# A change to a kernel

A Trainium2 kernel in Tile for eight cores. Each change is traced through the code before it is run; then its result is given, and at the end why.

## The inputs

From the reference program:

~~~python
kernel_name = 'mk_flamingo_gated_d1_seqx_r4_44239e'
~~~

The reference program's inputs, by name, type and shape, before any split over the cores:

~~~text
x: bfloat16 [16, 128, 256]
ctx_1024: bfloat16 [16, 128, 256]
g_xattn: bfloat16 [1]
g_ffn: bfloat16 [1]
L0_ffn_router_w: bfloat16 [256, 8]
L0_ffn_w1: bfloat16 [8, 256, 1024]
L0_ffn_b1: bfloat16 [8, 1024]
L0_ffn_w2: bfloat16 [8, 1024, 256]
L0_ffn_b2: bfloat16 [8, 256]
~~~

## The kernel

This version passes the check below.

~~~python
import numpy as np
import ml_dtypes
import concourse.bass as bass
import concourse.tile as tile
from concourse import mybir
BF = mybir.dt.bfloat16
F32 = mybir.dt.float32
U32 = mybir.dt.uint32
ACTF = mybir.ActivationFunctionType
ALU = mybir.AluOpType
P = 128
D = 256
S = 128
NB = 2
E = 8
H = 1024
HC = 8
C = 96
BIG = 512.0
EPS = 1e-5
CORES = ("core_a", "core_b", "hbm")
def input_shard_spec():
    return {"x": (CORES, None, None), "ctx_1024": (CORES, None, None)}
def _tables():
    heads, hd = 16, 16
    half = hd // 2
    gam = 1.0 - np.exp(np.linspace(np.log(1.0 / 32.0), np.log(1.0 / 512.0), heads))
    base = (np.arange(0, hd, 2, dtype=np.float64) + 0.4 * hd) / (1.4 * hd)
    pos = np.arange(S, dtype=np.float64)
    scale = base[None, :] ** (pos / 512.0)[:, None]
    inv = 1.0 / 10000.0 ** (np.arange(half, dtype=np.float64) / half)
    ang = pos[:, None] * inv[None, :]
    sgn = np.tile(np.array([-1.0, 1.0]), half)
    dec = gam[None, :] ** (pos - 64.0)[:, None]
    out = []
    for down in (True, False):
        sc = 1.0 / scale if down else scale
        dc = 1.0 / dec if down else dec
        cos = np.repeat(np.cos(ang) * sc, 2, axis=-1)
        sin = np.repeat(np.sin(ang) * sc, 2, axis=-1) * sgn[None, :]
        out.append((dc[:, :, None] * cos[:, None, :]).reshape(S, D))
        out.append((dc[:, :, None] * sin[:, None, :]).reshape(S, D))
    return np.concatenate(out, axis=1)
def _bf(a):
    return np.ascontiguousarray(a.astype(np.float32)).astype(ml_dtypes.bfloat16)
def _consts():
    p = np.arange(P)
    cols = {}
    cols["ident"] = np.eye(P)
    ml = p % 64
    cols["causal"] = (ml[:, None] <= np.arange(64)[None, :]).astype(np.float64)
    cols["bdiag"] = (p[:, None] // 16 == p[None, :] // 16).astype(np.float64)
    cols["even"] = ((p // 16) % 2 == 0).astype(np.float64)[:, None]
    cols["odd"] = ((p // 16) % 2 == 1).astype(np.float64)[:, None]
    cols["tri"] = (p[:, None] < p[None, :]).astype(np.float64)
    cols["ones"] = np.ones((P, P))
    cols["iotac"] = np.tile(np.arange(C, dtype=np.float64)[None, :], (P, 1))
    cols["iota8"] = np.tile(np.arange(E, dtype=np.float64)[None, :], (P, 1))
    cols["iotap"] = p.astype(np.float64)[:, None]
    sel = np.zeros((P, E * C))
    for e in range(E):
        sel[e, e * C:(e + 1) * C] = 1.0
    cols["erow"] = sel
    off, pos = {}, 0
    parts = []
    for k, v in cols.items():
        off[k] = (pos, v.shape[1])
        parts.append(v)
        pos += v.shape[1]
        if pos % 2:
            parts.append(np.zeros((P, 1)))
            pos += 1
    return np.concatenate(parts, axis=1), off
def kernel(tc, ins, outs):
    nc = tc.nc
    out = outs[0]
    x, ctx = ins["x"], ins["ctx_1024"]
    cst, off = _consts()
    t_dram = nc.inline_tensor(_bf(_tables()), name="rope_tables")
    c_dram = nc.inline_tensor(_bf(cst), name="const_cols")
    with tc.sbuf_pool(name="sb", bufs=1) as sb:
        cx = sb.tile([P, NB, D], BF, name="cx")
        nc.sync.dma_start(out=cx[:], in_=ctx.rearrange("b s d -> s b d"))
        tab = sb.tile([P, 4, D], BF, name="tab")
        nc.scalar.dma_start(out=tab[:], in_=t_dram[:].rearrange("p (a d) -> p a d", a=4))
        xs = sb.tile([P, NB, D], BF, name="xs")
        nc.sync.dma_start(out=xs[:], in_=x.rearrange("b s d -> s b d"))
        cc_ = sb.tile([P, cst.shape[1]], BF, name="cc_")
        nc.scalar.dma_start(out=cc_[:], in_=c_dram[:])
        def cv(k):
            o, n = off[k]
            return cc_[:, o:o + n]
        gx = sb.tile([P, 2], BF, name="gx")
        nc.gpsimd.dma_start(out=gx[:, 0:1], in_=ins["g_xattn"].rearrange("(o n) -> o n", o=1).to_broadcast([P, 1]))
        nc.gpsimd.dma_start(out=gx[:, 1:2], in_=ins["g_ffn"].rearrange("(o n) -> o n", o=1).to_broadcast([P, 1]))
        wr = sb.tile([P, 2, E], BF, name="wr")
        nc.gpsimd.dma_start(out=wr[:], in_=ins["L0_ffn_router_w"].rearrange("(c p) e -> p c e", p=P))
        b1r = sb.tile([64, P], BF, name="b1r")
        nc.gpsimd.dma_start(out=b1r[:], in_=ins["L0_ffn_b1"].rearrange("e (c p) -> (e c) p", p=P))
        b2 = sb.tile([E, D], BF, name="b2")
        nc.gpsimd.dma_start(out=b2[:], in_=ins["L0_ffn_b2"][:, :])
        w1, w2 = [], []
        for e in range(E):
            w1t = sb.tile([P, 2, H], BF, name=f"w1_{e}")
            nc.sync.dma_start(out=w1t[:], in_=ins["L0_ffn_w1"][e].rearrange("(c p) h -> p c h", p=P))
            w2t = sb.tile([P, HC, D], BF, name=f"w2_{e}")
            nc.sync.dma_start(out=w2t[:], in_=ins["L0_ffn_w2"][e].rearrange("(c p) d -> p c d", p=P))
            w1.append(w1t)
            w2.append(w2t)
        tg = sb.tile([P, 2], F32, name="tg")
        nc.scalar.activation(tg[:], gx[:], ACTF.Tanh)
        bst = sb.tile([P, NB, 6], F32, name="bst")
        mv = sb.tile([P, NB, 2], F32, name="mv")
        mhalf = sb.tile([P, NB], F32, name="mhalf")
        nc.gpsimd.memset(mhalf[:], -0.5)
        rs = sb.tile([P, NB], F32, name="rs")
        ve = sb.tile([P, NB], F32, name="ve")
        for b in range(NB):
            nc.vector.bn_stats(bst[:, b, :], xs[:, b, :])
        for b in range(NB):
            nc.vector.bn_aggr(mv[:, b, :], bst[:, b, :])
        nc.vector.tensor_scalar(ve[:], mv[:, :, 1], EPS, None, ALU.add)
        nc.gpsimd.tensor_tensor(rs[:], ve[:], mhalf[:], ALU.pow)
        xc = sb.tile([P, NB, D], BF, name="xc")
        for b in range(NB):
            nc.vector.tensor_scalar(xc[:, b, :], xs[:, b, :], mv[:, b, 0:1], None, ALU.subtract)
        def rope(src, ci, nm):
            a = sb.tile([P, NB, D], BF, name=f"ra_{nm}")
            s2 = sb.tile([P, NB, D], BF, name=f"rb_{nm}")
            q = sb.tile([P, NB, D], BF, name=f"rq_{nm}")
            cosb = tab[:, ci, :].unsqueeze(1).to_broadcast([P, NB, D])
            nc.vector.tensor_tensor(a[:], src[:], cosb, ALU.mult)
            sv = src[:].rearrange("p b (i two) -> p (b i) two", two=2)
            dv = s2[:].rearrange("p b (i two) -> p (b i) two", two=2)
            for b in range(NB):
                sv = src[:, b, :].rearrange("p (i two) -> p i two", two=2)
                dv = s2[:, b, :].rearrange("p (i two) -> p i two", two=2)
                tv = tab[:, ci + 1, :].rearrange("p (i two) -> p i two", two=2)
                nc.vector.tensor_tensor(dv, sv[:, :, ::-1], tv, ALU.mult)
            nc.vector.tensor_tensor(q[:], a[:], s2[:], ALU.add)
            return q
        kr = rope(cx, 0, "k")
        qr = rope(xc, 2, "q")
        kT = sb.tile([P, 4, P], BF, name="kT")
        qT = sb.tile([P, 4, 2, P], BF, name="qT")
        sm = [sb.tile([P, 4, 2, 64], BF, name=f"sm{r}") for r in range(4)]
        stt = sb.tile([P, 4, P], BF, name="stt")
        x1 = sb.tile([P, NB, D], F32, name="x1")
        ev = sb.tile([P, 2], F32, name="ev")
        nc.vector.tensor_copy(ev[:, 0:1], cv("even"))
        nc.vector.tensor_copy(ev[:, 1:2], cv("odd"))
        with tc.psum_pool(name="psa", bufs=1) as psa:
            tpk = psa.tile([P, 4, P], BF, name="tpk")
            for b in range(NB):
                for c in range(2):
                    nc.tensor.transpose(tpk[:, 2 * b + c, :], kr[:, b, c * P:(c + 1) * P], cv("ident"))
            nc.vector.tensor_copy(kT[:], tpk[:])
            tpq = psa.tile([P, 4, P], BF, name="tpq")
            for b in range(NB):
                for c in range(2):
                    nc.tensor.transpose(tpq[:, 2 * b + c, :], qr[:, b, c * P:(c + 1) * P], cv("ident"))
            for par in range(2):
                nc.scalar.activation(qT[:, :, par, :], tpq[:], ACTF.Copy, scale=ev[:, par:par + 1])
            st = psa.tile([P, 4, P], F32, name="st")
            for b in range(NB):
                for c in range(2):
                    nc.tensor.matmul(st[:, 2 * b + c, :], lhsT=kr[0:64, b, c * P:(c + 1) * P], rhs=cx[0:64, b, c * P:(c + 1) * P], start=True, stop=True)
            nc.vector.tensor_tensor(stt[:], st[:], cv("bdiag").unsqueeze(1).to_broadcast([P, 4, P]), ALU.mult)
            sps = [psa.tile([P, 4, 2, 64], F32, name=f"sps{r}") for r in range(4)]
            for r in range(4):
                for bc in range(4):
                    for blk in range(2):
                        nc.tensor.matmul(
                            sps[r][64 * blk:64 * blk + 64, bc, :, :],
                            lhsT=kT[32 * r:32 * r + 32, bc, 64 * blk:64 * blk + 64],
                            rhs=qT[32 * r:32 * r + 32, bc, :, 64 * blk:64 * blk + 64],
                            start=True, stop=True)
            for r in range(4):
                nc.vector.tensor_tensor(
                    sm[r][:].rearrange("p a b n -> p (a b) n"),
                    sps[r][:].rearrange("p a b n -> p (a b) n"),
                    cv("causal").unsqueeze(1).to_broadcast([P, 8, 64]), ALU.mult)
            o = psa.tile([P, NB, D], F32, name="o")
            first = True
            for b in range(NB):
                for c in range(2):
                    for par in range(2):
                        nc.tensor.matmul(o[64:128, b, c * P:(c + 1) * P], lhsT=qT[:, 2 * b + c, par, 64:128], rhs=stt[:, 2 * b + c, :],
                                         start=first, stop=False, skip_group_check=True)
                        first = False
            first = True
            for b in range(NB):
                for h in range(16):
                    c, r, par = h // 8, (h % 8) // 2, h % 2
                    for blk in range(2):
                        nc.tensor.matmul(
                            o[64 * blk:64 * blk + 64, b, h * 16:h * 16 + 16],
                            lhsT=sm[r][64 * blk:64 * blk + 64, 2 * b + c, par, :],
                            rhs=cx[64 * blk:64 * blk + 64, b, h * 16:h * 16 + 16],
                            start=(first and blk == 0), stop=True, skip_group_check=True)
                    first = False
            gr = sb.tile([P, NB], F32, name="gr")
            nc.vector.tensor_scalar(gr[:], rs[:], tg[:, 0:1], None, ALU.mult)
            for b in range(NB):
                nc.vector.scalar_tensor_tensor(x1[:, b, :], o[:, b, :], gr[:, b:b + 1], xs[:, b, :], ALU.mult, ALU.add)
        bst2 = sb.tile([P, NB, 6], F32, name="bst2")
        mv2 = sb.tile([P, NB, 2], F32, name="mv2")
        rs2 = sb.tile([P, NB], F32, name="rs2")
        ve2 = sb.tile([P, NB], F32, name="ve2")
        for b in range(NB):
            nc.vector.bn_stats(bst2[:, b, :], x1[:, b, :])
        for b in range(NB):
            nc.vector.bn_aggr(mv2[:, b, :], bst2[:, b, :])
        nc.vector.tensor_scalar(ve2[:], mv2[:, :, 1], EPS, None, ALU.add)
        nc.gpsimd.tensor_tensor(rs2[:], ve2[:], mhalf[:], ALU.pow)
        xn = sb.tile([P, NB, D], BF, name="xn")
        for b in range(NB):
            nc.vector.tensor_scalar(xn[:, b, :], x1[:, b, :], mv2[:, b, 0:1], rs2[:, b:b + 1], ALU.subtract, ALU.mult)
        with tc.psum_pool(name="psb", bufs=1) as psb:
            def small(shape, dt, nm):
                return psb.tile(shape, dt, name=nm, tag="m", bufs=2)
            b1p = small([P, 64], BF, "b1p")
            nc.tensor.transpose(b1p[:], b1r[:], cv("ident")[0:64, 0:64])
            b1T = sb.tile([P, 64], F32, name="b1T")
            nc.scalar.copy(b1T[:], b1p[:])
            xtp = small([P, 2, NB * P], BF, "xtp")
            for b in range(NB):
                for c in range(2):
                    nc.tensor.transpose(xtp[:, c, b * P:(b + 1) * P], xn[:, b, c * P:(c + 1) * P], cv("ident"))
            xnT = sb.tile([P, 2, NB * P], BF, name="xnT")
            nc.scalar.copy(xnT[:], xtp[:])
            lg = small([P, NB, E], F32, "lg")
            for b in range(NB):
                for c in range(2):
                    nc.tensor.matmul(lg[:, b, :], lhsT=xnT[:, c, b * P:(b + 1) * P], rhs=wr[:, c, :], start=(c == 0), stop=(c == 1))
            m8 = sb.tile([P, NB, 8], F32, name="m8")
            i8 = sb.tile([P, NB, 8], U32, name="i8")
            lgs = sb.tile([P, NB, E], F32, name="lgs")
            nc.vector.tensor_copy(lgs[:], lg[:])
            for b in range(NB):
                nc.vector.max(m8[:, b, :], lgs[:, b, :])
                nc.vector.max_index(i8[:, b, :], m8[:, b, :], lgs[:, b, :])
            dl = sb.tile([P, NB], F32, name="dl")
            nc.vector.tensor_tensor(dl[:], m8[:, :, 0], m8[:, :, 1], ALU.subtract)
            th = sb.tile([P, NB], F32, name="th")
            nc.scalar.activation(th[:], dl[:], ACTF.Tanh, scale=0.5)
            i2 = sb.tile([P, NB, 2], F32, name="i2")
            nc.vector.tensor_copy(i2[:], i8[:, :, 0:2])
            s1 = sb.tile([P, NB, E], BF, name="s1")
            s2 = sb.tile([P, NB, E], BF, name="s2")
            io8 = cv("iota8").unsqueeze(1).to_broadcast([P, NB, E])
            nc.vector.tensor_tensor(s1[:], io8, i2[:, :, 0:1].to_broadcast([P, NB, E]), ALU.is_equal)
            nc.vector.tensor_tensor(s2[:], io8, i2[:, :, 1:2].to_broadcast([P, NB, E]), ALU.is_equal)
            sel = sb.tile([P, NB, E], BF, name="sel")
            nc.vector.tensor_tensor(sel[:], s1[:], s2[:], ALU.add)
            rk = small([P, NB, E], F32, "rk")
            nc.tensor.matmul(rk[:, 0, :], lhsT=cv("tri"), rhs=sel[:, 0, :], start=True, stop=True)
            nc.tensor.matmul(rk[:, 1, :], lhsT=cv("ones"), rhs=sel[:, 0, :], start=True, stop=False)
            nc.tensor.matmul(rk[:, 1, :], lhsT=cv("tri"), rhs=sel[:, 1, :], start=False, stop=True)
            nsel = sb.tile([P, NB, E], F32, name="nsel")
            nc.vector.tensor_scalar(nsel[:], sel[:], -BIG, BIG, ALU.mult, ALU.add)
            rkm = sb.tile([P, NB, E], BF, name="rkm")
            nc.vector.tensor_tensor(rkm[:], rk[:], nsel[:], ALU.add)
            wt = sb.tile([P, 2, NB], F32, name="wt")
            nc.vector.tensor_scalar(wt[:, 0, :], th[:], 0.5, 0.5, ALU.mult, ALU.add)
            nc.vector.tensor_scalar(wt[:, 1, :], th[:], -0.5, 0.5, ALU.mult, ALU.add)
            d1 = sb.tile([P, NB, E], F32, name="d1")
            d2 = sb.tile([P, NB, E], F32, name="d2")
            nc.vector.tensor_tensor(d1[:], s1[:], wt[:, 0, :].unsqueeze(2).to_broadcast([P, NB, E]), ALU.mult)
            nc.vector.tensor_tensor(d2[:], s2[:], wt[:, 1, :].unsqueeze(2).to_broadcast([P, NB, E]), ALU.mult)
            nc.vector.tensor_tensor(d1[:], d1[:], d2[:], ALU.add)
            gt = sb.tile([P, NB, E], BF, name="gt")
            nc.vector.tensor_scalar(gt[:], d1[:], tg[:, 1:2], None, ALU.mult)
            rtp = small([E, 2, NB * P], BF, "rtp")
            for b in range(NB):
                nc.tensor.transpose(rtp[:, 0, b * P:(b + 1) * P], rkm[:, b, :], cv("ident"))
                nc.tensor.transpose(rtp[:, 1, b * P:(b + 1) * P], gt[:, b, :], cv("ident"))
            rT = sb.tile([E, 2, NB * P], BF, name="rT")
            nc.scalar.copy(rT[:], rtp[:])
            ops = [psb.tile([P, D], F32, name=f"ops{b}") for b in range(NB)]
            for b in range(NB):
                nc.tensor.matmul(ops[b][:], lhsT=rT[:, 1, b * P:(b + 1) * P], rhs=b2[:], start=True, stop=False)
            iotap = sb.tile([P, 1], F32, name="iotap")
            nc.vector.tensor_copy(iotap[:], cv("iotap"))
            rkf = sb.tile([P, NB, E], F32, name="rkf")
            nc.vector.tensor_copy(rkf[:], rkm[:])
            for e in range(E):
                pe = sb.tile([P, NB, C], BF, name="pe", bufs=3)
                for b in range(NB):
                    nc.vector.tensor_scalar(pe[:, b, :], cv("iotac"), rkf[:, b, e:e + 1], None, ALU.is_equal)
                xd = small([P, 2, C], F32, "xd")
                for c in range(2):
                    for b in range(NB):
                        nc.tensor.matmul(xd[:, c, :], lhsT=xn[:, b, c * P:(c + 1) * P], rhs=pe[:, b, :], start=(b == 0), stop=(b == 1))
                xds = sb.tile([P, 2, C], BF, name="xds", bufs=3)
                nc.vector.tensor_copy(xds[:], xd[:])
                gs = small([P, 512], F32, "gs")
                nc.tensor.matmul(gs[0:C, 0:256], lhsT=cv("erow")[0:E, e * C:(e + 1) * C], rhs=rT[:, 0, :], start=True, stop=True)
                pt = sb.tile([P, NB * P], BF, name="pt", bufs=3)
                nc.vector.tensor_scalar(pt[0:C, :], gs[0:C, 0:256], iotap[0:C, :], None, ALU.is_equal)
                for b in range(NB):
                    nc.tensor.matmul(gs[0:C, 256:257], lhsT=pe[:, b, :], rhs=gt[:, b, e:e + 1], start=(b == 0), stop=(b == 1), skip_group_check=True)
                gsl = sb.tile([P, 1], F32, name="gsl", bufs=3)
                nc.vector.tensor_copy(gsl[0:C, :], gs[0:C, 256:257])
                hT = sb.tile([P, HC, C], BF, name="hT", bufs=2)
                for half in range(2):
                    hp = psb.tile([P, 4, C], F32, name="hp", bufs=3)
                    for j in range(4):
                        hc = half * 4 + j
                        for c in range(2):
                            nc.tensor.matmul(hp[:, j, :], lhsT=w1[e][:, c, hc * P:(hc + 1) * P], rhs=xds[:, c, :], start=(c == 0), stop=(c == 1))
                    for j in range(4):
                        hc = half * 4 + j
                        nc.scalar.activation(hT[:, hc, :], hp[:, j, :], ACTF.Gelu, bias=b1T[:, e * HC + hc:e * HC + hc + 1])
                y = psb.tile([P, D], F32, name="y", bufs=1)
                for hc in range(HC):
                    nc.tensor.matmul(y[0:C, :], lhsT=hT[:, hc, :], rhs=w2[e][:, hc, :], start=(hc == 0), stop=(hc == HC - 1))
                ys = sb.tile([P, D], BF, name="ys", bufs=2)
                nc.vector.tensor_scalar(ys[0:C, :], y[0:C, :], gsl[0:C, :], None, ALU.mult)
                for b in range(NB):
                    nc.tensor.matmul(ops[b][:], lhsT=pt[0:C, b * P:(b + 1) * P], rhs=ys[0:C, :], start=False, stop=(e == E - 1))
            fin = sb.tile([P, NB, D], BF, name="fin")
            for b in range(NB):
                nc.vector.tensor_tensor(fin[:, b, :], ops[b][:], x1[:, b, :], ALU.add)
        every = sb.tile([P, 8, NB, D], BF, name="every")
        with tc.collective(replica_groups=[list(range(8))], shared_outs=[every[:]], sems=1) as cc:
            (recv,) = cc.sems
            inc = cc.remote_dma_broadcast_einops(every[:].rearrange("p r b d -> p r (b d)"), fin[:].rearrange("p b d -> p (b d)"), remote_sem=recv, repeat="R p f -> S p R f")
            cc.wait_inc(recv, inc, acquire=[every[:]])
        nc.sync.dma_start(out=out.rearrange("(r b) s d -> s (r b) d", r=8), in_=every[:].rearrange("p r b d -> p (r b) d"))
~~~

## The check

Each version is built for the chip and then run in the instruction-level simulator with its race detector on. The run must end, and the outputs must be finite and agree with the reference within bounds. A version can fail by a data race, a semaphore race, a deadlock, NaN or inf, wrong values, a read of memory that it has not written, or a refusal by the build. The simulator fills memory that was never written with NaN and refuses most reads of bytes that still belong to an earlier tile. Tile gives a tile its slot at its first write; tiles of one tag take their slots in the order in which the code first writes them, while other ready work may be reordered; a deadlock over slots is found when the kernel is built. The race detector takes semaphore waits and drains, with what follows from them, as order. Queue order serves between TensorE's matmuls and transposes, except in the row-tile case below; on another engine it does not order a compute instruction's write after an earlier compute instruction's read, whatever the distance. It also counts as data races, when nothing orders them, two engines on one PSUM bank and 32-partition quadrant, reads included; two matmuls from different row tiles of one tiling mode into one bank and quadrant; and two Pool instructions in which different Q7 cores both read or both write the same 16 partitions, the cores being counted from each operand's start partition. A wait on an engine's compute instruction covers its earlier compute instructions. Most reads of SBUF or PSUM bytes last written under another tensor's name are refused, padding included.

## Change 1, to the kernel above

~~~diff
--- before.py
+++ after.py
@@ -16,7 +16,8 @@
 H = 1024
 HC = 8
 C = 96
-BIG = 512.0
+BIG = 256.0
+NSPIN = (5, 3)
 EPS = 1e-5
 CORES = ("core_a", "core_b", "hbm")
 def input_shard_spec():
@@ -32,6 +33,7 @@
     ang = pos[:, None] * inv[None, :]
     sgn = np.tile(np.array([-1.0, 1.0]), half)
     dec = gam[None, :] ** (pos - 64.0)[:, None]
+    swap = np.arange(D) ^ 1
     out = []
     for down in (True, False):
         sc = 1.0 / scale if down else scale
@@ -39,30 +41,12 @@
         cos = np.repeat(np.cos(ang) * sc, 2, axis=-1)
         sin = np.repeat(np.sin(ang) * sc, 2, axis=-1) * sgn[None, :]
         out.append((dc[:, :, None] * cos[:, None, :]).reshape(S, D))
-        out.append((dc[:, :, None] * sin[:, None, :]).reshape(S, D))
-    return np.concatenate(out, axis=1)
+        out.append((dc[:, :, None] * sin[:, None, :]).reshape(S, D)[:, swap])
+    return out
 def _bf(a):
     return np.ascontiguousarray(a.astype(np.float32)).astype(ml_dtypes.bfloat16)
-def _consts():
-    p = np.arange(P)
-    cols = {}
-    cols["ident"] = np.eye(P)
-    ml = p % 64
-    cols["causal"] = (ml[:, None] <= np.arange(64)[None, :]).astype(np.float64)
-    cols["bdiag"] = (p[:, None] // 16 == p[None, :] // 16).astype(np.float64)
-    cols["even"] = ((p // 16) % 2 == 0).astype(np.float64)[:, None]
-    cols["odd"] = ((p // 16) % 2 == 1).astype(np.float64)[:, None]
-    cols["tri"] = (p[:, None] < p[None, :]).astype(np.float64)
-    cols["ones"] = np.ones((P, P))
-    cols["iotac"] = np.tile(np.arange(C, dtype=np.float64)[None, :], (P, 1))
-    cols["iota8"] = np.tile(np.arange(E, dtype=np.float64)[None, :], (P, 1))
-    cols["iotap"] = p.astype(np.float64)[:, None]
-    sel = np.zeros((P, E * C))
-    for e in range(E):
-        sel[e, e * C:(e + 1) * C] = 1.0
-    cols["erow"] = sel
-    off, pos = {}, 0
-    parts = []
+def _pack(cols):
+    off, pos, parts = {}, 0, []
     for k, v in cols.items():
         off[k] = (pos, v.shape[1])
         parts.append(v)
@@ -71,25 +55,50 @@
             parts.append(np.zeros((P, 1)))
             pos += 1
     return np.concatenate(parts, axis=1), off
+def _consts():
+    p = np.arange(P)
+    ml = p % 64
+    a = {}
+    a["ident"] = np.eye(P)
+    a["even"] = ((p // 16) % 2 == 0).astype(np.float64)[:, None]
+    a["odd"] = ((p // 16) % 2 == 1).astype(np.float64)[:, None]
+    a["causal"] = (ml[:, None] <= np.arange(64)[None, :]).astype(np.float64)
+    a["bdiag"] = (p[:, None] // 16 == p[None, :] // 16).astype(np.float64)
+    b = {}
+    b["tri"] = (p[:, None] < p[None, :]).astype(np.float64) - BIG * np.eye(P)
+    b["ones"] = np.ones((P, P))
+    b["iotac"] = np.tile(np.arange(C, dtype=np.float64)[None, :], (P, 1)) - BIG
+    b["iota8"] = np.tile(np.arange(E, dtype=np.float64)[None, :], (P, 1))
+    return _pack(a), _pack(b)
 def kernel(tc, ins, outs):
     nc = tc.nc
     out = outs[0]
     x, ctx = ins["x"], ins["ctx_1024"]
-    cst, off = _consts()
-    t_dram = nc.inline_tensor(_bf(_tables()), name="rope_tables")
-    c_dram = nc.inline_tensor(_bf(cst), name="const_cols")
+    (ca, offa), (cb, offb) = _consts()
+    tabs = _tables()
+    tk_dram = nc.inline_tensor(_bf(np.concatenate(tabs[0:2], axis=1)), name="rope_k")
+    tq_dram = nc.inline_tensor(_bf(np.concatenate(tabs[2:4], axis=1)), name="rope_q")
+    ca_dram = nc.inline_tensor(_bf(ca), name="const_a")
+    cb_dram = nc.inline_tensor(_bf(cb), name="const_b")
     with tc.sbuf_pool(name="sb", bufs=1) as sb:
+        xs = sb.tile([P, NB, D], BF, name="xs")
+        nc.sync.dma_start(out=xs[:], in_=x.rearrange("b s d -> s b d"))
+        tk = sb.tile([P, 2, D], BF, name="tk")
+        nc.scalar.dma_start(out=tk[:], in_=tk_dram[:].rearrange("p (a d) -> p a d", a=2))
         cx = sb.tile([P, NB, D], BF, name="cx")
         nc.sync.dma_start(out=cx[:], in_=ctx.rearrange("b s d -> s b d"))
-        tab = sb.tile([P, 4, D], BF, name="tab")
-        nc.scalar.dma_start(out=tab[:], in_=t_dram[:].rearrange("p (a d) -> p a d", a=4))
-        xs = sb.tile([P, NB, D], BF, name="xs")
-        nc.sync.dma_start(out=xs[:], in_=x.rearrange("b s d -> s b d"))
-        cc_ = sb.tile([P, cst.shape[1]], BF, name="cc_")
-        nc.scalar.dma_start(out=cc_[:], in_=c_dram[:])
+        cat = sb.tile([P, ca.shape[1]], BF, name="cat")
+        nc.scalar.dma_start(out=cat[:], in_=ca_dram[:])
+        tq = sb.tile([P, 2, D], BF, name="tq")
+        nc.scalar.dma_start(out=tq[:], in_=tq_dram[:].rearrange("p (a d) -> p a d", a=2))
+        cbt = sb.tile([P, cb.shape[1]], BF, name="cbt")
+        nc.sync.dma_start(out=cbt[:], in_=cb_dram[:])
         def cv(k):
-            o, n = off[k]
-            return cc_[:, o:o + n]
+            if k in offa:
+                o, n = offa[k]
+                return cat[:, o:o + n]
+            o, n = offb[k]
+            return cbt[:, o:o + n]
         gx = sb.tile([P, 2], BF, name="gx")
         nc.gpsimd.dma_start(out=gx[:, 0:1], in_=ins["g_xattn"].rearrange("(o n) -> o n", o=1).to_broadcast([P, 1]))
         nc.gpsimd.dma_start(out=gx[:, 1:2], in_=ins["g_ffn"].rearrange("(o n) -> o n", o=1).to_broadcast([P, 1]))
@@ -107,12 +116,18 @@
             nc.sync.dma_start(out=w2t[:], in_=ins["L0_ffn_w2"][e].rearrange("(c p) d -> p c d", p=P))
             w1.append(w1t)
             w2.append(w2t)
+        nc.scalar.preload_act_table(ACTF.Gelu)
+        mhalf = sb.tile([P, NB], F32, name="mhalf")
+        nc.gpsimd.memset(mhalf[:], -0.5)
+        warm = sb.tile([P, NB], F32, name="warm")
+        nc.gpsimd.memset(warm[:], 1.0)
+        nc.gpsimd.tensor_tensor(warm[:], warm[:], mhalf[:], ALU.pow)
+        dum = sb.tile([P, 512], BF, name="dum")
+        nc.vector.memset(dum[:], 0.0)
         tg = sb.tile([P, 2], F32, name="tg")
         nc.scalar.activation(tg[:], gx[:], ACTF.Tanh)
         bst = sb.tile([P, NB, 6], F32, name="bst")
         mv = sb.tile([P, NB, 2], F32, name="mv")
-        mhalf = sb.tile([P, NB], F32, name="mhalf")
-        nc.gpsimd.memset(mhalf[:], -0.5)
         rs = sb.tile([P, NB], F32, name="rs")
         ve = sb.tile([P, NB], F32, name="ve")
         for b in range(NB):
@@ -121,118 +136,135 @@
             nc.vector.bn_aggr(mv[:, b, :], bst[:, b, :])
         nc.vector.tensor_scalar(ve[:], mv[:, :, 1], EPS, None, ALU.add)
         nc.gpsimd.tensor_tensor(rs[:], ve[:], mhalf[:], ALU.pow)
+        rsg = sb.tile([P, NB], F32, name="rsg")
+        nc.gpsimd.tensor_tensor(rsg[:], rs[:], tg[:, 0:1].to_broadcast([P, NB]), ALU.mult)
+        def rope(src, tab, nm):
+            pr = sb.tile([P, NB, 2, D], BF, name=f"pr_{nm}")
+            for b in range(NB):
+                nc.vector.tensor_tensor(pr[:, b, :, :], src[:, b, :].unsqueeze(1).to_broadcast([P, 2, D]), tab[:], ALU.mult)
+            return pr
+        def swapped(ap):
+            return ap.rearrange("p (i two) -> p i two", two=2)[:, :, ::-1]
+        kp = rope(cx, tk, "k")
         xc = sb.tile([P, NB, D], BF, name="xc")
         for b in range(NB):
-            nc.vector.tensor_scalar(xc[:, b, :], xs[:, b, :], mv[:, b, 0:1], None, ALU.subtract)
-        def rope(src, ci, nm):
-            a = sb.tile([P, NB, D], BF, name=f"ra_{nm}")
-            s2 = sb.tile([P, NB, D], BF, name=f"rb_{nm}")
-            q = sb.tile([P, NB, D], BF, name=f"rq_{nm}")
-            cosb = tab[:, ci, :].unsqueeze(1).to_broadcast([P, NB, D])
-            nc.vector.tensor_tensor(a[:], src[:], cosb, ALU.mult)
-            sv = src[:].rearrange("p b (i two) -> p (b i) two", two=2)
-            dv = s2[:].rearrange("p b (i two) -> p (b i) two", two=2)
-            for b in range(NB):
-                sv = src[:, b, :].rearrange("p (i two) -> p i two", two=2)
-                dv = s2[:, b, :].rearrange("p (i two) -> p i two", two=2)
-                tv = tab[:, ci + 1, :].rearrange("p (i two) -> p i two", two=2)
-                nc.vector.tensor_tensor(dv, sv[:, :, ::-1], tv, ALU.mult)
-            nc.vector.tensor_tensor(q[:], a[:], s2[:], ALU.add)
-            return q
-        kr = rope(cx, 0, "k")
-        qr = rope(xc, 2, "q")
+            nc.vector.tensor_scalar(xc[:, b, :], xs[:, b, :], mv[:, b, 0:1], rsg[:, b:b + 1], ALU.subtract, ALU.mult)
+        qp = rope(xc, tq, "q")
         kT = sb.tile([P, 4, P], BF, name="kT")
         qT = sb.tile([P, 4, 2, P], BF, name="qT")
-        sm = [sb.tile([P, 4, 2, 64], BF, name=f"sm{r}") for r in range(4)]
+        sm = [sb.tile([P, 8, 64], BF, name=f"sm{r}") for r in range(4)]
         stt = sb.tile([P, 4, P], BF, name="stt")
-        x1 = sb.tile([P, NB, D], F32, name="x1")
+        x1 = sb.tile([P, NB, D], BF, name="x1")
         ev = sb.tile([P, 2], F32, name="ev")
-        nc.vector.tensor_copy(ev[:, 0:1], cv("even"))
-        nc.vector.tensor_copy(ev[:, 1:2], cv("odd"))
+        nc.gpsimd.tensor_copy(ev[:, 0:1], cv("even"))
+        nc.gpsimd.tensor_copy(ev[:, 1:2], cv("odd"))
+        bst2 = sb.tile([P, NB, 6], F32, name="bst2")
+        mv2 = sb.tile([P, NB, 2], F32, name="mv2")
+        rs2 = sb.tile([P, NB], F32, name="rs2")
+        ve2 = sb.tile([P, NB], F32, name="ve2")
         with tc.psum_pool(name="psa", bufs=1) as psa:
-            tpk = psa.tile([P, 4, P], BF, name="tpk")
-            for b in range(NB):
-                for c in range(2):
-                    nc.tensor.transpose(tpk[:, 2 * b + c, :], kr[:, b, c * P:(c + 1) * P], cv("ident"))
-            nc.vector.tensor_copy(kT[:], tpk[:])
-            tpq = psa.tile([P, 4, P], BF, name="tpq")
-            for b in range(NB):
-                for c in range(2):
-                    nc.tensor.transpose(tpq[:, 2 * b + c, :], qr[:, b, c * P:(c + 1) * P], cv("ident"))
-            for par in range(2):
-                nc.scalar.activation(qT[:, :, par, :], tpq[:], ACTF.Copy, scale=ev[:, par:par + 1])
+            sps = [psa.tile([P, 8, 64], F32, name=f"sps{r}") for r in range(4)]
+            def spin(n):
+                for i in range(n):
+                    nc.tensor.matmul(sps[3][:].rearrange("p a n -> p (a n)"), lhsT=dum[:, 0:P], rhs=dum[:], start=True, stop=True)
+            def turn(dst, pr, b, c):
+                cs = slice(c * P, (c + 1) * P)
+                nc.tensor.matmul(dst, lhsT=pr[:, b, 0, cs], rhs=cv("ident"), start=True, stop=False)
+                nc.tensor.matmul(dst, lhsT=swapped(pr[:, b, 1, cs]), rhs=cv("ident"), start=False, stop=True)
+            spin(NSPIN[0])
+            tpk = psa.tile([P, 4, P], F32, name="tpk")
+            for b in range(NB):
+                for c in range(2):
+                    turn(tpk[:, 2 * b + c, :], kp, b, c)
+            nc.scalar.copy(kT[:], tpk[:])
+            o = psa.tile([P, NB, D], F32, name="o")
+            for b in range(NB):
+                nc.tensor.matmul(o[:, b, :], lhsT=cv("ident"), rhs=xs[:, b, :], start=(b == 0), stop=False, skip_group_check=True)
             st = psa.tile([P, 4, P], F32, name="st")
             for b in range(NB):
                 for c in range(2):
-                    nc.tensor.matmul(st[:, 2 * b + c, :], lhsT=kr[0:64, b, c * P:(c + 1) * P], rhs=cx[0:64, b, c * P:(c + 1) * P], start=True, stop=True)
-            nc.vector.tensor_tensor(stt[:], st[:], cv("bdiag").unsqueeze(1).to_broadcast([P, 4, P]), ALU.mult)
-            sps = [psa.tile([P, 4, 2, 64], F32, name=f"sps{r}") for r in range(4)]
+                    cs = slice(c * P, (c + 1) * P)
+                    nc.tensor.matmul(st[:, 2 * b + c, :], lhsT=kp[0:64, b, 0, cs], rhs=cx[0:64, b, cs], start=True, stop=False)
+                    nc.tensor.matmul(st[:, 2 * b + c, :], lhsT=swapped(kp[0:64, b, 1, cs]), rhs=cx[0:64, b, cs], start=False, stop=True)
+            nc.scalar.copy(stt[:], st[:])
+            nc.gpsimd.tensor_tensor(stt[:], stt[:], cv("bdiag").unsqueeze(1).to_broadcast([P, 4, P]), ALU.mult)
+            spin(NSPIN[1])
+            tpq = psa.tile([P, 4, P], F32, name="tpq")
+            for b in range(NB):
+                for c in range(2):
+                    turn(tpq[:, 2 * b + c, :], qp, b, c)
+            nc.scalar.activation(qT[:, :, 0, :], tpq[:], ACTF.Copy, scale=ev[:, 0:1])
+            nc.vector.tensor_scalar(qT[:, :, 1, :], tpq[:], ev[:, 1:2], None, ALU.mult)
             for r in range(4):
                 for bc in range(4):
                     for blk in range(2):
                         nc.tensor.matmul(
-                            sps[r][64 * blk:64 * blk + 64, bc, :, :],
+                            sps[r][64 * blk:64 * blk + 64, 2 * bc:2 * bc + 2, :],
                             lhsT=kT[32 * r:32 * r + 32, bc, 64 * blk:64 * blk + 64],
                             rhs=qT[32 * r:32 * r + 32, bc, :, 64 * blk:64 * blk + 64],
                             start=True, stop=True)
-            for r in range(4):
-                nc.vector.tensor_tensor(
-                    sm[r][:].rearrange("p a b n -> p (a b) n"),
-                    sps[r][:].rearrange("p a b n -> p (a b) n"),
-                    cv("causal").unsqueeze(1).to_broadcast([P, 8, 64]), ALU.mult)
-            o = psa.tile([P, NB, D], F32, name="o")
-            first = True
+            cau = cv("causal").unsqueeze(1).to_broadcast([P, 8, 64])
+            nc.vector.tensor_tensor(sm[0][:], sps[0][:], cau, ALU.mult)
+            nc.scalar.copy(sm[1][:], sps[1][:])
+            nc.gpsimd.tensor_tensor(sm[1][:], sm[1][:], cau, ALU.mult)
+            nc.vector.tensor_tensor(sm[2][:], sps[2][:], cau, ALU.mult)
+            nc.scalar.copy(sm[3][:], sps[3][:])
+            nc.vector.tensor_tensor(sm[3][:], sm[3][:], cau, ALU.mult)
             for b in range(NB):
                 for c in range(2):
                     for par in range(2):
                         nc.tensor.matmul(o[64:128, b, c * P:(c + 1) * P], lhsT=qT[:, 2 * b + c, par, 64:128], rhs=stt[:, 2 * b + c, :],
-                                         start=first, stop=False, skip_group_check=True)
-                        first = False
-            first = True
-            for b in range(NB):
-                for h in range(16):
-                    c, r, par = h // 8, (h % 8) // 2, h % 2
-                    for blk in range(2):
-                        nc.tensor.matmul(
-                            o[64 * blk:64 * blk + 64, b, h * 16:h * 16 + 16],
-                            lhsT=sm[r][64 * blk:64 * blk + 64, 2 * b + c, par, :],
-                            rhs=cx[64 * blk:64 * blk + 64, b, h * 16:h * 16 + 16],
-                            start=(first and blk == 0), stop=True, skip_group_check=True)
-                    first = False
-            gr = sb.tile([P, NB], F32, name="gr")
-            nc.vector.tensor_scalar(gr[:], rs[:], tg[:, 0:1], None, ALU.mult)
-            for b in range(NB):
-                nc.vector.scalar_tensor_tensor(x1[:, b, :], o[:, b, :], gr[:, b:b + 1], xs[:, b, :], ALU.mult, ALU.add)
-        bst2 = sb.tile([P, NB, 6], F32, name="bst2")
-        mv2 = sb.tile([P, NB, 2], F32, name="mv2")
-        rs2 = sb.tile([P, NB], F32, name="rs2")
-        ve2 = sb.tile([P, NB], F32, name="ve2")
-        for b in range(NB):
-            nc.vector.bn_stats(bst2[:, b, :], x1[:, b, :])
+                                         start=False, stop=False, skip_group_check=True)
+            for r in (0, 2, 1, 3):
+                for b in range(NB):
+                    for c in range(2):
+                        for par in range(2):
+                            h = c * 8 + r * 2 + par
+                            for blk in range(2):
+                                nc.tensor.matmul(
+                                    o[64 * blk:64 * blk + 64, b, h * 16:h * 16 + 16],
+                                    lhsT=sm[r][64 * blk:64 * blk + 64, 2 * (2 * b + c) + par, :],
+                                    rhs=cx[64 * blk:64 * blk + 64, b, h * 16:h * 16 + 16],
+                                    start=False, stop=True, skip_group_check=True)
+            for b in range(NB):
+                nc.scalar.copy(x1[:, b, :], o[:, b, :])
+            for b in range(NB):
+                nc.vector.bn_stats(bst2[:, b, :], o[:, b, :])
         for b in range(NB):
             nc.vector.bn_aggr(mv2[:, b, :], bst2[:, b, :])
         nc.vector.tensor_scalar(ve2[:], mv2[:, :, 1], EPS, None, ALU.add)
         nc.gpsimd.tensor_tensor(rs2[:], ve2[:], mhalf[:], ALU.pow)
         xn = sb.tile([P, NB, D], BF, name="xn")
-        for b in range(NB):
-            nc.vector.tensor_scalar(xn[:, b, :], x1[:, b, :], mv2[:, b, 0:1], rs2[:, b:b + 1], ALU.subtract, ALU.mult)
         with tc.psum_pool(name="psb", bufs=1) as psb:
             def small(shape, dt, nm):
                 return psb.tile(shape, dt, name=nm, tag="m", bufs=2)
+            wm = small([P, E], F32, "wm")
+            for c in range(2):
+                nc.tensor.matmul(wm[:], lhsT=cv("ones"), rhs=wr[:, c, :], start=(c == 0), stop=(c == 1))
+            wmm = sb.tile([P, E], F32, name="wmm")
+            nc.scalar.activation(wmm[:], wm[:], ACTF.Copy, scale=1.0 / D)
+            wcf = sb.tile([P, 2, E], F32, name="wcf")
+            whl = sb.tile([P, 2, 2, E], BF, name="whl")
+            nc.gpsimd.tensor_tensor(wcf[:], wr[:], wmm[:].unsqueeze(1).to_broadcast([P, 2, E]), ALU.subtract)
+            nc.gpsimd.tensor_copy(whl[:, 0, :, :], wcf[:])
+            nc.gpsimd.tensor_tensor(whl[:, 1, :, :], wcf[:], whl[:, 0, :, :], ALU.subtract)
+            xtp = small([P, 2, NB * P], BF, "xtp")
+            for b in range(NB):
+                for c in range(2):
+                    nc.tensor.transpose(xtp[:, c, b * P:(b + 1) * P], x1[:, b, c * P:(c + 1) * P], cv("ident"))
+            x1T = sb.tile([P, 2, NB * P], BF, name="x1T")
+            nc.scalar.copy(x1T[:], xtp[:])
+            lg = small([P, NB, E], F32, "lg")
+            for b in range(NB):
+                k = 0
+                for c in range(2):
+                    for hl in range(2):
+                        nc.tensor.matmul(lg[:, b, :], lhsT=x1T[:, c, b * P:(b + 1) * P], rhs=whl[:, hl, c, :], start=(k == 0), stop=(k == 3))
+                        k += 1
             b1p = small([P, 64], BF, "b1p")
             nc.tensor.transpose(b1p[:], b1r[:], cv("ident")[0:64, 0:64])
             b1T = sb.tile([P, 64], F32, name="b1T")
             nc.scalar.copy(b1T[:], b1p[:])
-            xtp = small([P, 2, NB * P], BF, "xtp")
-            for b in range(NB):
-                for c in range(2):
-                    nc.tensor.transpose(xtp[:, c, b * P:(b + 1) * P], xn[:, b, c * P:(c + 1) * P], cv("ident"))
-            xnT = sb.tile([P, 2, NB * P], BF, name="xnT")
-            nc.scalar.copy(xnT[:], xtp[:])
-            lg = small([P, NB, E], F32, "lg")
-            for b in range(NB):
-                for c in range(2):
-                    nc.tensor.matmul(lg[:, b, :], lhsT=xnT[:, c, b * P:(b + 1) * P], rhs=wr[:, c, :], start=(c == 0), stop=(c == 1))
             m8 = sb.tile([P, NB, 8], F32, name="m8")
             i8 = sb.tile([P, NB, 8], U32, name="i8")
             lgs = sb.tile([P, NB, E], F32, name="lgs")
@@ -240,88 +272,109 @@
             for b in range(NB):
                 nc.vector.max(m8[:, b, :], lgs[:, b, :])
                 nc.vector.max_index(i8[:, b, :], m8[:, b, :], lgs[:, b, :])
+            i2 = sb.tile([P, NB, 2], F32, name="i2")
+            nc.vector.tensor_copy(i2[:], i8[:, :, 0:2])
+            s12 = sb.tile([P, NB, 2, E], BF, name="s12")
+            for b in range(NB):
+                nc.vector.tensor_tensor(s12[:, b, :, :], cv("iota8").unsqueeze(1).to_broadcast([P, 2, E]),
+                                        i2[:, b, :].unsqueeze(2).to_broadcast([P, 2, E]), ALU.is_equal)
+            rk = small([P, NB, E], F32, "rk")
+            for k in range(2):
+                nc.tensor.matmul(rk[:, 0, :], lhsT=cv("tri"), rhs=s12[:, 0, k, :], start=(k == 0), stop=(k == 1))
+            for k in range(2):
+                nc.tensor.matmul(rk[:, 1, :], lhsT=cv("ones"), rhs=s12[:, 0, k, :], start=(k == 0), stop=False)
+            for k in range(2):
+                nc.tensor.matmul(rk[:, 1, :], lhsT=cv("tri"), rhs=s12[:, 1, k, :], start=False, stop=(k == 1))
+            rkm = sb.tile([P, NB, E], BF, name="rkm")
+            for b in range(NB):
+                nc.vector.tensor_scalar(xn[:, b, :], x1[:, b, :], mv2[:, b, 0:1], rs2[:, b:b + 1], ALU.subtract, ALU.mult)
+            nc.vector.tensor_copy(rkm[:], rk[:])
             dl = sb.tile([P, NB], F32, name="dl")
-            nc.vector.tensor_tensor(dl[:], m8[:, :, 0], m8[:, :, 1], ALU.subtract)
+            nc.gpsimd.tensor_tensor(dl[:], m8[:, :, 0], m8[:, :, 1], ALU.subtract)
+            nc.gpsimd.tensor_tensor(dl[:], dl[:], rs2[:], ALU.mult)
             th = sb.tile([P, NB], F32, name="th")
             nc.scalar.activation(th[:], dl[:], ACTF.Tanh, scale=0.5)
-            i2 = sb.tile([P, NB, 2], F32, name="i2")
-            nc.vector.tensor_copy(i2[:], i8[:, :, 0:2])
-            s1 = sb.tile([P, NB, E], BF, name="s1")
-            s2 = sb.tile([P, NB, E], BF, name="s2")
-            io8 = cv("iota8").unsqueeze(1).to_broadcast([P, NB, E])
-            nc.vector.tensor_tensor(s1[:], io8, i2[:, :, 0:1].to_broadcast([P, NB, E]), ALU.is_equal)
-            nc.vector.tensor_tensor(s2[:], io8, i2[:, :, 1:2].to_broadcast([P, NB, E]), ALU.is_equal)
-            sel = sb.tile([P, NB, E], BF, name="sel")
-            nc.vector.tensor_tensor(sel[:], s1[:], s2[:], ALU.add)
-            rk = small([P, NB, E], F32, "rk")
-            nc.tensor.matmul(rk[:, 0, :], lhsT=cv("tri"), rhs=sel[:, 0, :], start=True, stop=True)
-            nc.tensor.matmul(rk[:, 1, :], lhsT=cv("ones"), rhs=sel[:, 0, :], start=True, stop=False)
-            nc.tensor.matmul(rk[:, 1, :], lhsT=cv("tri"), rhs=sel[:, 1, :], start=False, stop=True)
-            nsel = sb.tile([P, NB, E], F32, name="nsel")
-            nc.vector.tensor_scalar(nsel[:], sel[:], -BIG, BIG, ALU.mult, ALU.add)
-            rkm = sb.tile([P, NB, E], BF, name="rkm")
-            nc.vector.tensor_tensor(rkm[:], rk[:], nsel[:], ALU.add)
-            wt = sb.tile([P, 2, NB], F32, name="wt")
-            nc.vector.tensor_scalar(wt[:, 0, :], th[:], 0.5, 0.5, ALU.mult, ALU.add)
-            nc.vector.tensor_scalar(wt[:, 1, :], th[:], -0.5, 0.5, ALU.mult, ALU.add)
-            d1 = sb.tile([P, NB, E], F32, name="d1")
-            d2 = sb.tile([P, NB, E], F32, name="d2")
-            nc.vector.tensor_tensor(d1[:], s1[:], wt[:, 0, :].unsqueeze(2).to_broadcast([P, NB, E]), ALU.mult)
-            nc.vector.tensor_tensor(d2[:], s2[:], wt[:, 1, :].unsqueeze(2).to_broadcast([P, NB, E]), ALU.mult)
-            nc.vector.tensor_tensor(d1[:], d1[:], d2[:], ALU.add)
+            wt = sb.tile([P, NB, 2], F32, name="wt")
+            nc.gpsimd.tensor_scalar(wt[:, :, 0], th[:], 0.5, 0.5, ALU.mult, ALU.add)
+            nc.gpsimd.tensor_scalar(wt[:, :, 1], th[:], -0.5, 0.5, ALU.mult, ALU.add)
+            nc.gpsimd.tensor_scalar(wt[:], wt[:], tg[:, 1:2], None, ALU.mult)
+            d12 = sb.tile([P, NB, 2, E], F32, name="d12")
+            nc.gpsimd.tensor_tensor(d12[:], s12[:], wt[:].unsqueeze(3).to_broadcast([P, NB, 2, E]), ALU.mult)
             gt = sb.tile([P, NB, E], BF, name="gt")
-            nc.vector.tensor_scalar(gt[:], d1[:], tg[:, 1:2], None, ALU.mult)
-            rtp = small([E, 2, NB * P], BF, "rtp")
-            for b in range(NB):
-                nc.tensor.transpose(rtp[:, 0, b * P:(b + 1) * P], rkm[:, b, :], cv("ident"))
-                nc.tensor.transpose(rtp[:, 1, b * P:(b + 1) * P], gt[:, b, :], cv("ident"))
-            rT = sb.tile([E, 2, NB * P], BF, name="rT")
-            nc.scalar.copy(rT[:], rtp[:])
-            ops = [psb.tile([P, D], F32, name=f"ops{b}") for b in range(NB)]
-            for b in range(NB):
-                nc.tensor.matmul(ops[b][:], lhsT=rT[:, 1, b * P:(b + 1) * P], rhs=b2[:], start=True, stop=False)
-            iotap = sb.tile([P, 1], F32, name="iotap")
-            nc.vector.tensor_copy(iotap[:], cv("iotap"))
-            rkf = sb.tile([P, NB, E], F32, name="rkf")
-            nc.vector.tensor_copy(rkf[:], rkm[:])
-            for e in range(E):
-                pe = sb.tile([P, NB, C], BF, name="pe", bufs=3)
+            nc.gpsimd.tensor_tensor(gt[:], d12[:, :, 0, :], d12[:, :, 1, :], ALU.add)
+            ops = psb.tile([P, NB, D], F32, name="ops")
+            for b in range(NB):
+                nc.tensor.matmul(ops[:, b, :], lhsT=cv("ident"), rhs=x1[:, b, :], start=(b == 0), stop=False, skip_group_check=True)
+            xds, pts, gsl, hTs = [None] * 4, [None] * 4, [None] * 4, [None] * E
+            yss = [None] * E
+            def prep(p):
+                pe = sb.tile([P, NB, 2, C], BF, name="pe", bufs=3)
                 for b in range(NB):
-                    nc.vector.tensor_scalar(pe[:, b, :], cv("iotac"), rkf[:, b, e:e + 1], None, ALU.is_equal)
-                xd = small([P, 2, C], F32, "xd")
-                for c in range(2):
-                    for b in range(NB):
-                        nc.tensor.matmul(xd[:, c, :], lhsT=xn[:, b, c * P:(c + 1) * P], rhs=pe[:, b, :], start=(b == 0), stop=(b == 1))
-                xds = sb.tile([P, 2, C], BF, name="xds", bufs=3)
-                nc.vector.tensor_copy(xds[:], xd[:])
-                gs = small([P, 512], F32, "gs")
-                nc.tensor.matmul(gs[0:C, 0:256], lhsT=cv("erow")[0:E, e * C:(e + 1) * C], rhs=rT[:, 0, :], start=True, stop=True)
-                pt = sb.tile([P, NB * P], BF, name="pt", bufs=3)
-                nc.vector.tensor_scalar(pt[0:C, :], gs[0:C, 0:256], iotap[0:C, :], None, ALU.is_equal)
-                for b in range(NB):
-                    nc.tensor.matmul(gs[0:C, 256:257], lhsT=pe[:, b, :], rhs=gt[:, b, e:e + 1], start=(b == 0), stop=(b == 1), skip_group_check=True)
-                gsl = sb.tile([P, 1], F32, name="gsl", bufs=3)
-                nc.vector.tensor_copy(gsl[0:C, :], gs[0:C, 256:257])
-                hT = sb.tile([P, HC, C], BF, name="hT", bufs=2)
+                    nc.vector.tensor_tensor(pe[:, b, :, :], cv("iotac").unsqueeze(1).to_broadcast([P, 2, C]),
+                                            rkm[:, b, 2 * p:2 * p + 2].unsqueeze(2).to_broadcast([P, 2, C]), ALU.is_equal)
+                xd = small([P, 2, 2 * C], F32, "xd")
+                for c in range(2):
+                    for b in range(NB):
+                        nc.tensor.matmul(xd[:, c, :], lhsT=xn[:, b, c * P:(c + 1) * P], rhs=pe[:, b, :, :].rearrange("p e s -> p (e s)"), start=(b == 0), stop=(b == 1))
+                xds[p] = sb.tile([P, 2, 2 * C], BF, name="xds", bufs=2)
+                nc.scalar.copy(xds[p][:], xd[:])
+                ptp = small([P, 2, NB * P], BF, "ptp")
+                for j in range(2):
+                    for b in range(NB):
+                        nc.tensor.transpose(ptp[0:C, j, b * P:(b + 1) * P], pe[:, b, j, :], cv("ident"))
+                pts[p] = sb.tile([P, 2, NB * P], BF, name="pts", bufs=3)
+                nc.vector.tensor_copy(pts[p][0:C], ptp[0:C])
+                gs = small([P, 2], F32, "gs")
+                for j in range(2):
+                    for b in range(NB):
+                        nc.tensor.matmul(gs[0:C, j:j + 1], lhsT=pe[:, b, j, :], rhs=gt[:, b, 2 * p + j:2 * p + j + 1], start=(b == 0), stop=(b == 1))
+                gsl[p] = sb.tile([P, 2], F32, name="gsl", bufs=3)
+                nc.vector.tensor_copy(gsl[p][0:C, :], gs[0:C, :])
+            def mm1(e):
+                p, j = e // 2, e % 2
+                hTs[e] = sb.tile([P, HC, C], BF, name="hT", bufs=2)
                 for half in range(2):
                     hp = psb.tile([P, 4, C], F32, name="hp", bufs=3)
-                    for j in range(4):
-                        hc = half * 4 + j
+                    for q in range(4):
+                        hc = half * 4 + q
                         for c in range(2):
-                            nc.tensor.matmul(hp[:, j, :], lhsT=w1[e][:, c, hc * P:(hc + 1) * P], rhs=xds[:, c, :], start=(c == 0), stop=(c == 1))
-                    for j in range(4):
-                        hc = half * 4 + j
-                        nc.scalar.activation(hT[:, hc, :], hp[:, j, :], ACTF.Gelu, bias=b1T[:, e * HC + hc:e * HC + hc + 1])
-                y = psb.tile([P, D], F32, name="y", bufs=1)
+                            nc.tensor.matmul(hp[:, q, :], lhsT=w1[e][:, c, hc * P:(hc + 1) * P], rhs=xds[p][:, c, j * C:(j + 1) * C], start=(c == 0), stop=(c == 1))
+                    hb = sb.tile([P, 4, C], F32, name="hb", bufs=3)
+                    o1 = e * HC + half * 4
+                    nc.vector.tensor_tensor(hb[:], hp[:], b1T[:, o1:o1 + 4].unsqueeze(2).to_broadcast([P, 4, C]), ALU.add)
+                    nc.scalar.activation(hTs[e][:, half * 4:half * 4 + 4, :], hb[:], ACTF.Gelu)
+            def mm2(e):
+                y = psb.tile([P, D], F32, name="y", bufs=2)
                 for hc in range(HC):
-                    nc.tensor.matmul(y[0:C, :], lhsT=hT[:, hc, :], rhs=w2[e][:, hc, :], start=(hc == 0), stop=(hc == HC - 1))
-                ys = sb.tile([P, D], BF, name="ys", bufs=2)
-                nc.vector.tensor_scalar(ys[0:C, :], y[0:C, :], gsl[0:C, :], None, ALU.mult)
+                    nc.tensor.matmul(y[0:C, :], lhsT=hTs[e][:, hc, :], rhs=w2[e][:, hc, :], start=(hc == 0), stop=(hc == HC - 1))
+                yss[e] = sb.tile([P, D], BF, name="ys", bufs=2)
+                nc.scalar.activation(yss[e][0:C, :], y[0:C, :], ACTF.Copy, scale=gsl[e // 2][0:C, e % 2:e % 2 + 1])
+            def comb(e):
                 for b in range(NB):
-                    nc.tensor.matmul(ops[b][:], lhsT=pt[0:C, b * P:(b + 1) * P], rhs=ys[0:C, :], start=False, stop=(e == E - 1))
+                    nc.tensor.matmul(ops[:, b, :], lhsT=pts[e // 2][0:C, e % 2, b * P:(b + 1) * P], rhs=yss[e][0:C, :], start=False, stop=(e == E - 1), skip_group_check=True)
+            prep(0)
+            for e in range(E):
+                mm1(e)
+                if e % 2 == 0 and e < E - 2:
+                    prep(e // 2 + 1)
+                if e == 0:
+                    gtp = small([E, NB * P], BF, "gtp")
+                    for b in range(NB):
+                        nc.tensor.transpose(gtp[:, b * P:(b + 1) * P], gt[:, b, :], cv("ident"))
+                    gT = sb.tile([E, NB * P], BF, name="gT")
+                    nc.vector.tensor_copy(gT[:], gtp[:])
+                    for b in range(NB):
+                        nc.tensor.matmul(ops[:, b, :], lhsT=gT[:, b * P:(b + 1) * P], rhs=b2[:], start=False, stop=False, skip_group_check=True)
+                if e > 0:
+                    mm2(e - 1)
+                if e > 1:
+                    comb(e - 2)
+            mm2(E - 1)
+            comb(E - 2)
+            comb(E - 1)
             fin = sb.tile([P, NB, D], BF, name="fin")
-            for b in range(NB):
-                nc.vector.tensor_tensor(fin[:, b, :], ops[b][:], x1[:, b, :], ALU.add)
+            nc.scalar.copy(fin[:, 0, :], ops[:, 0, :])
+            nc.vector.tensor_copy(fin[:, 1, :], ops[:, 1, :])
         every = sb.tile([P, 8, NB, D], BF, name="every")
         with tc.collective(replica_groups=[list(range(8))], shared_outs=[every[:]], sems=1) as cc:
             (recv,) = cc.sems
~~~

### Trace

1. Hunks, in order.
- Constants: `BIG` becomes 256, `NSPIN` is new, the sin tables are column-swapped, the constants split into two packs, `tri` and `iotac` shifted by `BIG`.
- Loads: `tk`, `tq`, `cat`, `cbt` replace `tab`, `cc_`; sync and scalar queues.
- Warm-up: `preload_act_table`, `warm`, `dum`.
- Rope: `pr_*` products; the pair sum moves into TensorE accumulation.
- Attention: `psa` tiles `sps0..3`, `tpk`, `o`, `st`, `tpq`; `x1` becomes bf16; masks go to ScalarE, Pool and VectorE.
- Router: centred weights `wmm`, `wcf`, `whl`; `s12`, `rk`, `rkm`, `wt`, `d12`, `gt`.
- Experts: one `ops` bank, `prep`/`mm1`/`mm2`/`comb` pipeline, tags `m`, `hp`, `y`, `xds`, `pts`, `gsl`, `hT`, `hb`, `ys`.

2. Rope. Before: s2[j] = src[j^1]·sin[j]. Now `[:, swap]` gives tab[j] = sin[j^1], so pr1[j] = src[j]·sin[j^1], and `swapped` reads pr1[j^1] = src[j^1]·sin[j]. Equal. `tabs[0:2]` is the down pair for k, `tabs[2:4]` the pair for q, as `ci` 0 and 2 were.

3. Is `lhsT=swapped(...)` legal? The pattern is [P, 64, 2] with steps 2 and -1, 128 columns. Only dim 0 carries partitions, and later dims are element steps. It is bf16 at a 2-byte start. The Trainium skill does not forbid a negative step on the stationary operand; its Fast Weight Load range even includes negative column steps. A builder check on a 3-D `lhsT` is not shown, so a small doubt remains.

4. PSUM in `psa`. Each `sps` tile is 8·64·4 = 2048 bytes, four banks; `tpk`, `o`, `st`, `tpq` are 2048 bytes each. Total 8 of 8. In `psb`: `m` 2, `ops` 2·256·4 = 2048 so 1, `hp` 3, `y` 2. Total 8. `xd` is 2·192·4 = 1536 bytes, inside one bank.

5. Spins write `sps[3]` with `start=True` from `dum`, which is memset first. Every column of `sps[3]` is later rewritten with `start=True` by bc 0..3 and blk 0..1. No reader sees the zeros. Each `sps[r]` receives its attention products from row tile r only; the spin is a full-array matmul, not another row tile of that mode. No conflict.

6. The `o` group. The identity matmul for b=0 has `start=True` on all 128 partitions, clearing the bank's bits; b=1 finds columns 256..511 clear and overwrites. That matches the PSUM page of the Trainium skill: `first_mm` on the first matmul only. The cross matmuls then add on partitions 64..127, and the blocks add on both halves, all `start=False`. Row tile 0 goes to partitions 0..63 and row tile 64 to 64..127, so quadrants are disjoint. Result: x + attention, because q was scaled by `rsg` = rs·tanh(g), linear in q.

7. Head indices: `h = c * 8 + r * 2 + par`. The score for (bc, par) lies at 2·bc+par; the read is `2 * (2 * b + c) + par`. First trip r=0, b=0: h=0, index 0. Last r=3, b=1, c=1, par=1: h=15, index 7. Both match the written layout.

8. Two engines on one bank. `tpq` is read by ScalarE then VectorE; `o` by `nc.scalar.copy` and `bn_stats`; `ops` by ScalarE and VectorE at the end. Could they collide? All are within one tensor, and Tile serializes same-bank pairs of two engines within a tensor. Closed.

9. Pool operands are all SBUF, among them `stt`, `sm[1]`, `ev`, `rsg`, `wcf`, `whl`, `dl`, `wt`, `d12`, `gt`. All start at partition 0, so each core stays on its own 16 partitions. PSUM contents reach SBUF first, as in `sm[1]` by `nc.scalar.copy`. In-place masks read and write the same elements in one instruction.

10. Router values. `wm` sums both c halves, so `wmm` is the mean over 256 rows. x1·(w − mean) equals the uncentred-mean-free logit without rs2; rs2 > 0, so the order of experts is unchanged, and `dl` is multiplied by `rs2` before `Tanh`. hi + lo bf16 weights keep the precision. `x1` rounding to bf16 is comparable with the former `xn` rounding, and the output is bf16.

11. Ranks. `tri` has −256 on its diagonal, so a selected token gets rank − 256 and an unselected one rank ≥ 0. `iotac` holds −256..−161. bf16 holds integers exactly up to 256 in magnitude, so slots 0..95 match exactly. An unselected value is never negative, and a selected rank ≥ 96 lies above −161, so neither matches. b=1 adds the `ones` count of b=0. `rk[:, 1]` starting clears bits of a finished `rk[:, 0]` only.

12. Gates: `wt[:, :, 0]` = 0.5+0.5·th, `[:, :, 1]` = 0.5−0.5·th, times `tg[:, 1:2]`; `d12` spreads them on `s12`, summed to `gt`. Same as before.

13. Tag `m`, two slots, first writes: wm, xtp, lg, b1p, rk, xd0, ptp0, gs0, xd1, ptp1, gs1, gtp, xd2 and on. lg waits on `wmm`'s read of wm; b1p on `x1T`; rk on `lgs`; xd0 on `b1T`; ptp0 on `rkm`; gs0 on `xds`. Each releasing reader depends only on earlier tiles. gs0 needs `gt`, whose Pool and ScalarE chain needs `lgs`, already read. No cycle.

14. Pipeline slots. `hT` (2): mm1(2) needs mm2(0), done in trip e=1. `ys` (2): mm2(e−1) in trip e needs comb(e−3), issued in trip e−1. `xds` (2): prep(2) in trip 2 needs mm1(1), earlier. `pts` (3): prep(3) in trip 4 needs comb(1), trip 3. `gsl` (3): prep(3) needs mm2(1), trip 2. Last: trip 7 does mm2(6), comb(5); then mm2(7), comb(6), comb(7). All eight experts combine.

15. Is there an unwritten read? Transposes fill `ptp[0:C]` for both j and b; the copy reads `[0:C]`. `ys`, `y`, `gsl` and `gs` are used on 0:C only. `xn` is written before prep(0). Pack padding is zeros and is loaded by DMA. Closed.

16. Accumulation in `ops`: b=0 identity starts, b=1 overwrites clear bits, then bias K=8 and combines K=96 add with `start=False`, all at row 0. The `b1T` slice e·8+half·4 matches hc. `hb` reads one PSUM and one SBUF input, which is legal.

17. Weighing: no fault was found. The riskiest new access is the reversed 3-D stationary operand of step 3, closed for addressing by the swap identity of step 2, with builder acceptance unseen; `preload_act_table` is likewise unseen. The forecast is a pass.

Verdict before the run: it passes the check (chance of passing: 79 in 100).

### Result

The version was refused by the build.

~~~text
AssertionError: matmul: the stationary operand (lhsT) lowers to [[1024, 128], [2, 64], [-1, 2]], which must be a [K, M] pattern with exactly one free dimension (got 3 dims including the partition dim); slice or rearrange lhsT so its free dims merge (the compiler back end: "RHS AP can only have one free dimension")
~~~

## Trying a fix

The build refuses a matmul whose `lhsT` has more than one free dimension. Step 3 left exactly this doubt open. `swapped(pr[:, b, 1, cs])` in `turn` keeps 64 pairs and two reversed elements: `[2, 64], [-1, 2]` after `[1024, 128]`, where 1024 is the row NB·2·D of `pr_k` or `pr_q`. Steps 2 and -1 cannot merge. The `st` products repeat the slip through `swapped(kp[0:64, b, 1, cs])`. The pair swap runs over output partitions, so neither `rhs` nor the output can carry it. A repair can store the sine product already swapped and give TensorE plain columns. VectorE can read `src` reversed, as the passing kernel did. The `[:, swap]` of the sine tables served only the refused reads, so it goes too; the pair sum stays in PSUM.

~~~diff
--- before.py
+++ after.py
@@ -34,5 +34,4 @@
     sgn = np.tile(np.array([-1.0, 1.0]), half)
     dec = gam[None, :] ** (pos - 64.0)[:, None]
-    swap = np.arange(D) ^ 1
     out = []
     for down in (True, False):
@@ -42,5 +41,5 @@
         sin = np.repeat(np.sin(ang) * sc, 2, axis=-1) * sgn[None, :]
         out.append((dc[:, :, None] * cos[:, None, :]).reshape(S, D))
-        out.append((dc[:, :, None] * sin[:, None, :]).reshape(S, D)[:, swap])
+        out.append((dc[:, :, None] * sin[:, None, :]).reshape(S, D))
     return out
 def _bf(a):
@@ -142,5 +141,8 @@
             pr = sb.tile([P, NB, 2, D], BF, name=f"pr_{nm}")
             for b in range(NB):
-                nc.vector.tensor_tensor(pr[:, b, :, :], src[:, b, :].unsqueeze(1).to_broadcast([P, 2, D]), tab[:], ALU.mult)
+                nc.vector.tensor_tensor(pr[:, b, 0, :], src[:, b, :], tab[:, 0, :], ALU.mult)
+                dv = pr[:, b, 1, :].rearrange("p (i two) -> p i two", two=2)
+                tv = tab[:, 1, :].rearrange("p (i two) -> p i two", two=2)
+                nc.vector.tensor_tensor(dv, swapped(src[:, b, :]), tv, ALU.mult)
             return pr
         def swapped(ap):
@@ -171,5 +173,5 @@
                 cs = slice(c * P, (c + 1) * P)
                 nc.tensor.matmul(dst, lhsT=pr[:, b, 0, cs], rhs=cv("ident"), start=True, stop=False)
-                nc.tensor.matmul(dst, lhsT=swapped(pr[:, b, 1, cs]), rhs=cv("ident"), start=False, stop=True)
+                nc.tensor.matmul(dst, lhsT=pr[:, b, 1, cs], rhs=cv("ident"), start=False, stop=True)
             spin(NSPIN[0])
             tpk = psa.tile([P, 4, P], F32, name="tpk")
@@ -186,5 +188,5 @@
                     cs = slice(c * P, (c + 1) * P)
                     nc.tensor.matmul(st[:, 2 * b + c, :], lhsT=kp[0:64, b, 0, cs], rhs=cx[0:64, b, cs], start=True, stop=False)
-                    nc.tensor.matmul(st[:, 2 * b + c, :], lhsT=swapped(kp[0:64, b, 1, cs]), rhs=cx[0:64, b, cs], start=False, stop=True)
+                    nc.tensor.matmul(st[:, 2 * b + c, :], lhsT=kp[0:64, b, 1, cs], rhs=cx[0:64, b, cs], start=False, stop=True)
             nc.scalar.copy(stt[:], st[:])
             nc.gpsimd.tensor_tensor(stt[:], stt[:], cv("bdiag").unsqueeze(1).to_broadcast([P, 4, P]), ALU.mult)
~~~

Every stationary operand now has one free dimension with step 1. The sine half stores src[j^1]·sin[j], and the second accumulating matmul adds it to the cosine half, so the values are those of the old rope. The reversed VectorE read has the form that already passed. `swapped` is defined before `rope` is called, and no space total changes. The remaining risk is a fault behind this one: the new router, Pool operands, tag `m`, or the preloaded table. A pass is more likely. Chance of passing: 77 in 100.

The patched version passed the check.

The run confirms that plain `lhsT` slices and the slots of the whole change build and that its values and races pass in the simulator; the patched version was not run on a chip. It cures the fault and adds no order. It gives up the swapped sine table and the single broadcast multiply: each `rope` call issues four VectorE multiplies instead of two. No run tested the other hunks alone, so none is proven by itself.

## Why change 1 failed

The deciding rule comes from the message: a matmul's `lhsT` must be a [K, M] pattern with exactly one free dimension. Legal addressing of each element does not meet it.

Before the change, the reversed view `sv[:, :, ::-1]` was an input of a VectorE multiply only. TensorE then took `kr` and `qr` through the plain column slice `c * P:(c + 1) * P`, a single run of step 1.

On a chip. The build refuses this version, so no program exists and nothing reaches a chip.

The trace in hindsight. Step 3 went wrong. It wrote the pattern down correctly, "[P, 64, 2] with steps 2 and -1, 128 columns", then leaned on "The Trainium skill does not forbid a negative step on the stationary operand". That each element can be addressed does not settle what the builder accepts, and the Fast Weight Load range describes one column step and not two. It named the right question, "A builder check on a 3-D `lhsT` is not shown, so a small doubt remains", but did not test whether the two free dims merge into one.

The printed sign was that every `lhsT` in the passing kernel is a slice with one free dim. Step 17 named the operand as riskiest, closed only its addressing, and forecast a pass with builder acceptance unseen. Its other unseen point, `preload_act_table`, was accepted: the patched version keeps that line and passed.

Step 10 describes the centring in muddled words: x1·(w − mean) equals (x1 − mean of x1)·w.

To carry over. When a change gives a matmul's `lhsT` a new view, permuted, reversed or otherwise, write its [step, count] list and check that the free dims merge into one; correct addressing does not settle that.
